# A change to a kernel

A Trainium2 kernel in raw Bass. Each change is traced through the code before it is run; then its result is given, and at the end why.

## The inputs

The reference program's inputs, by name, type and shape:

~~~text
x: float32 [64, 32, 512]
ctx_512: float32 [64, 257, 256]
L0_xattn_Wq: float32 [512, 512]
L0_xattn_Wkv: float32 [1024, 256]
L0_xattn_Wo: float32 [512, 512]
L0_attn_wq: float32 [512, 512]
L0_attn_w_down: float32 [512, 256]
L0_attn_wk_up: float32 [256, 512]
L0_attn_wv_up: float32 [256, 512]
L0_attn_wo: float32 [512, 512]
L0_ffn_Wr: float32 [512, 8]
L0_ffn_W1: float32 [8, 512, 768]
L0_ffn_W2: float32 [8, 768, 512]
L0_ffn_W3: float32 [8, 512, 768]
~~~

## The kernel

This version passes the check below. Parts that the changes do not touch are left out, as marked.

~~~python
from contextlib import ExitStack
import numpy as np
import concourse.bass as bass
from concourse import mybir
from concourse.alu_op_type import AluOpType as ALU
F32 = mybir.dt.float32
F32R = mybir.dt.float32r
I32 = mybir.dt.int32
U32 = mybir.dt.uint32
ACT = mybir.ActivationFunctionType
AX_X = mybir.AxisListType.X
P = 128
# ... lines 13 to 58 left out
def cross_attention(nc, x_in, ctx_in, Wq, Wkv, Wo, x_res, ident, quad_mask, vlast_dram, ahead,
# ... lines 60 to 65 left out
    NQ = C // P
    HD = 32
    BT = P // HD
    CH = 2
# ... lines 70 to 73 left out
    with ExitStack() as ctx:
        def sb(name, shape, dt=F32):
            return ctx.enter_context(nc.sbuf_tensor(name, shape, dt))
        def sem(name):
            return ctx.enter_context(nc.semaphore(name))
# ... lines 79 to 98 left out
        def statistics(dve, i):
# ... lines 100 to 104 left out
            dve.tensor_scalar(mv[:, 1:2], mv[:, 1:2], EPS, None, ALU.add).then_inc(v_ln, 1)
# ... lines 106 to 115 left out
        with ExitStack() as setup:
            def sbs(name, shape, dt=F32):
                return setup.enter_context(nc.sbuf_tensor(name, shape, dt))
# ... lines 119 to 138 left out
            n_split = sum(1 for j in jobs if j[2][1] is not None)
            with nc.Block() as block:
# ... lines 141 to 188 left out
                def _(act):
                    for n, (_load, blocks, (hi, _lo), width) in enumerate(jobs):
                        act.wait_ge(turned, n + 1)
                        act.copy(hi, psum[n % 6][:, 0:len(blocks) * width]).then_inc(hi_done, 1)
                    act.wait_ge(turned, len(jobs) + 1)
                    act.copy(Kl_hi[:].rearrange("p m b -> p (m b)"), psum[6][:, 0:NQ * B]).then_inc(hi_done, 1)
                    act.wait_ge(turned, len(jobs) + 2)
                    act.copy(vl_hi[:], psum[7][0:B, :]).then_inc(hi_done, 1)
# ... lines 197 to 242 left out
        with nc.Block() as block:
# ... lines 244 to 263 left out
            def transpose_z(pe, s, i, j):
                pe.wait_ge(z_got[j], 16 * i + 16)
                for k in range(KL):
                    for c in range(CH):
                        at = (k * CH + c) * P
                        mm = pe.transpose(bank_misc[:, at:at + P], z_in[:, j, c, k * P:(k + 1) * P], ident[:])
# ... lines 270 to 381 left out
            def own_heads(eng, i, j, hhs, done, pe_first):
                for hh in hhs:
                    r = slice(hh * HD, (hh + 1) * HD)
                    src = bank_o[r, :].rearrange("p (m q) -> p m q", m=NQ)[:, :, hh * HD:(hh + 1) * HD]
                    dst = OT[r, :, j * HD:(j + 1) * HD]
                    op = eng.copy(dst, src) if pe_first else eng.tensor_copy(dst, src)
                op.then_inc(done, 1)
            @block.scalar
            def _(act):
                def z_hi(s):
                    act.wait_ge(pe_T, s + 1)
                    act.copy(zT_hi[:].rearrange("p k c q -> p (k c q)"), bank_misc[:]).then_inc(a_T, 1)
                def x_out(i):
                    act.wait_ge(pe_X, i + 1)
                    act.copy(xnT[:].rearrange("p k q -> p (k q)"), bank_misc[:]).then_inc(a_X, 1)
# ... lines 397 to 400 left out
                def spread_hi(i):
                    act.wait_ge(a_Q, i + 1)
                    need(act, pe_S, 4 * BT * i)
                    for hh in range(4):
                        r = slice(hh * HD, (hh + 1) * HD)
                        op = act.copy(Q_hi[r, :, :, r], Qp[r, :].rearrange("p (m b t) -> p m b t", m=NQ, b=BT))
                    op.then_inc(a_Qh, 1)
                def pt_out(s):
                    act.wait_ge(pe_PT, 2 * s + 2)
                    act.copy(PT[:, 1].rearrange("p m q -> p (m q)"), bank_pt[1][:]).then_inc(a_PT, 1)
                    act.wait_ge(pe_PL, s + 1)
                    need(act, g_PL, s)
                    act.copy(pl_parts[:], bank_o[0:LAST_ROWS, 0:P]).then_inc(a_PL, 1)
                def ot_hi(i):
                    act.wait_ge(a_O, BT * i + BT)
                    act.wait_ge(v_O, BT * i + BT)
                    act.copy(OT_hi[:], OT[:]).then_inc(a_OT, 1)
# ... lines 418 to 426 left out
                def body(i, first, last):
                    for j in range(BT):
                        s = BT * i + j
                        some = not (first and j == 0)
                        for h in range(2):
                            act.wait_ge(pe_K, 2 * s + h + 1)
                            act.copy(K_hi[:, 2 * h:2 * h + 2, 0:LAST],
# ... lines 434 to 438 left out
                        for c in range(CH):
                            act.wait_ge(pe_V, 2 * s + c + 1)
                            act.copy(V[:, j % 2, c, :], bank_kv[c][:]).then_inc(a_V, 1)
# ... lines 442 to 464 left out
            def _(dve):
# ... lines 466 to 470 left out
                def spread_lo(i):
                    dve.wait_ge(a_Qh, i + 1)
                    for hh in range(4):
                        r = slice(hh * HD, (hh + 1) * HD)
# ... lines 475 to 477 left out
                def pt_out(s, i, j):
# ... lines 479 to 484 left out
                    low = slice(LO_ROW, LAST_ROWS)
# ... lines 486 to 495 left out
                def add_residual(i):
                    dve.wait_ge(pe_OP, i + 1)
                    dve.tensor_tensor(x_res[:, i, :], bank_misc[:], x_res[:, i, :], ALU.add).then_inc(v_OP, 1)
# ... lines 499 to 501 left out
                def body(i, first, last):
                    for j in range(BT):
# ... lines 504 to 521 left out
                        for m in range(NQ):
# ... lines 523 to 525 left out
                            dve.tensor_reduce(nmax[:, m:m + 1], bank_s[m][:, 0:NK], AX_X, ALU.max,
# ... lines 527 to 575 left out
    def done(self, op, name):
        assert self.names[self.next] == name, (name, self.names[self.next])
        self.next = (self.next + 1) % len(self.names)
        return op.then_inc(self.sem, 1)
    def wait(self, eng, i, name):
        need(eng, self.sem, len(self.names) * i + self.names.index(name) + 1)
def statistics(dve, steps, i, suffix, x, st6, mv, waiter):
    dve.memset(waiter[:], 0.0)
    steps.done(dve.bn_stats(st6[:], x), "stats" + suffix)
    steps.wait(dve, i, "stats" + suffix)
    dve.memset(waiter[:], 0.0)
    steps.done(dve.bn_aggr(mv[:], st6[:]), "aggr" + suffix)
    steps.wait(dve, i, "aggr" + suffix)
    steps.done(dve.tensor_scalar(mv[:, 1:2], mv[:, 1:2], EPS, None, ALU.add), "eps" + suffix)
def normalise(dve, steps, pool_steps, i, suffix, x, mv, rstd, out):
    pool_steps.wait(dve, i, "rstd" + suffix)
    steps.done(dve.tensor_scalar(out[:], x, mv[:, 0:1], rstd[:], ALU.subtract, ALU.mult), "xn" + suffix)
class SelfAttentionWeights:
    def __init__(self, nc, ctx, wq, w_down, wk_up, wv_up, wo, Wr, rope):
        def sb(name, shape):
            return ctx.enter_context(nc.sbuf_tensor(name, shape, F32))
        def rows(name, w):
            return sb(name, [P, w.shape[0] // P, w.shape[1]])
        self.q, self.down, self.k, self.v, self.o = (rows(*a) for a in (
            ("sa_wq", wq), ("sa_down", w_down), ("sa_wk", wk_up), ("sa_wv", wv_up), ("sa_wo", wo)))
        self.router = rows("sa_wr", Wr)
        self.rope = sb("rope_t", [P, 2, rope.shape[1] // 2])
        self.got = ctx.enter_context(nc.semaphore("sa_w_got"))
        self.loads = [(dst, src.rearrange("(k p) c -> p k c", p=P)) for dst, src in (
            (self.q, wq), (self.down, w_down), (self.k, wk_up), (self.v, wv_up), (self.o, wo), (self.router, Wr))]
        self.loads.append((self.rope, rope.rearrange("p (a d) -> p a d", a=2)))
    def load(self, sp):
        for dst, src in self.loads:
            sp.dma_start(dst[:], src).then_inc(self.got, 16)
    def wait(self, eng):
        eng.wait_ge(self.got, 16 * len(self.loads))
def self_attention_and_routing(nc, w, zeroed, ahead, finish, x_res, ident, xs_dram,
                               gate_w, row_all, pick_all, count, region, Tlen):
    n_tile, C = x_res.shape[1], x_res.shape[2]
    E = w.router.shape[2]
    L = w.down.shape[2]
    KC, KL, NQ, HD, BT = C // P, L // P, C // P, 32, P // Tlen
    NH = C // HD
    SCALE = HD ** -0.5
    assert HD == Tlen
    with ExitStack() as ctx:
        def sb(name, shape, dt=F32):
            return ctx.enter_context(nc.sbuf_tensor(name, shape, dt))
        def steps(name, names):
            return Steps(ctx.enter_context(nc.semaphore(name)), names)
        Wdown, Wg, rope_t = w.down, w.router, w.rope
        Wq_hi, Wq_lo = sb("sa_wq_hi", [P, KC, C], F32R), sb("sa_wq_lo", [P, KC, C], F32R)
        Wk_hi, Wk_lo = sb("sa_wk_hi", [P, KL, C], F32R), sb("sa_wk_lo", [P, KL, C], F32R)
        Wv_hi, Wv_lo = sb("sa_wv_hi", [P, KL, C], F32R), sb("sa_wv_lo", [P, KL, C], F32R)
        Wo_hi, Wo_lo = sb("sa_wo_hi", [P, KC, C], F32R), sb("sa_wo_lo", [P, KC, C], F32R)
        split_weights = [(w.k, Wk_hi, Wk_lo), (w.q, Wq_hi, Wq_lo), (w.v, Wv_hi, Wv_lo), (w.o, Wo_hi, Wo_lo)]
        below = sb("below", [P, P])
        ones = sb("ones", [P, P])
        rank8 = sb("rank8", [P, E])
        start8 = sb("start8", [P, E])
        mhalf = sb("sa_mhalf", [P, 1])
        xn, xnT = sb("sa_xn", [P, C]), sb("sa_xnT", [P, KC, P])
        xT_hi, xT_lo = sb("sa_xT_hi", [P, KC, P], F32R), sb("sa_xT_lo", [P, KC, P], F32R)
        latT_hi, latT_lo = sb("latT_hi", [P, KL, P], F32R), sb("latT_lo", [P, KL, P], F32R)
        qraw, kraw = sb("qraw", [P, C]), sb("kraw", [P, C])
        part_cos, part_sin = sb("part_cos", [P, C]), sb("part_sin", [P, C])
        qr, kr = sb("qr", [P, C]), sb("kr", [P, C])
        Vt = sb("Vt", [P, C])
        Qd = sb("Qd", [P, NQ, BT, P])
        KT = sb("sa_KT", [P, NQ, P])
        Ex, Pm = sb("Ex", [P, NQ * BT, Tlen]), sb("Pm", [P, NQ, P])
        mx, sm, ri = sb("mx", [P, NQ * BT]), sb("sm", [P, NQ * BT]), sb("ri", [P, NQ * BT])
        PTd = sb("PTd", [P, NQ, BT, P])
        OT_hi, OT_lo = sb("sa_OT_hi", [P, NQ, P], F32R), sb("sa_OT_lo", [P, NQ, P], F32R)
        xn2, xn2T = sb("xn2", [P, C]), sb("xn2T", [P, KC, P])
        st6, mv, rstd = sb("sa_st6", [P, 6]), sb("sa_mv", [P, 2]), sb("sa_rstd", [P, 1])
        st6b, mvb, rstdb = sb("sb_st6", [P, 6]), sb("sb_mv", [P, 2]), sb("sb_rstd", [P, 1])
        waiter, carrier = sb("sa_waiter", [P, 1]), sb("sa_carrier", [P, 1])
        lg, cand = sb("lg", [P, E]), sb("cand", [P, E])
        oh = sb("oh", [P, 2, E])
        best, top = sb("best", [P, 2]), sb("top", [P, 2])
        both, dest = sb("both", [P, E]), sb("dest", [P, E])
        prod, posf = sb("prod", [P, 2, E]), sb("posf", [P, 2])
        idx = sb("idx", [P, 2], U32)
        dl, ex = sb("dl", [P, 1]), sb("ex", [P, 2])
        bank = [ctx.enter_context(nc.psum_tensor(f"sa_bank{i}", [P, 512], F32)) for i in range(8)]
        c_set = ctx.enter_context(nc.semaphore("sa_c_set"))
        w_hi, w_lo = ctx.enter_context(nc.semaphore("sa_w_hi")), ctx.enter_context(nc.semaphore("sa_w_lo"))
        sent = ctx.enter_context(nc.semaphore("rows_sent"))
        pX, aX, vX = steps("pX", "XT"), steps("aX", "xnT hi"), steps("vX", "lo")
# ... lines 666 to 675 stand in the diff
        def has(i, k):
            return not isinstance(i, int) or i + k < n_tile
        def tiles(eng, body):
            for i in range(2):
                body(i)
            with eng.Fori(2, n_tile - 2) as i:
                body(i)
            for i in range(n_tile - 2, n_tile):
                body(i)
        bank_pv = [bank[b] for b in (6, 7, 4, 5)]
        def flat(t):
            return t[:].rearrange("p k c -> p (k c)")
        with nc.Block() as block:
            @block.sync
            def _(sp):
                ahead(sp)
            @block.tensor
            def _(pe):
                def A_turn(i):
                    vL.wait(pe, i, "xn")
                    aX.wait(pe, i - 1, "xnT")
                    aD.wait(pe, i - 3, "xt2")
                    for k in range(KC):
                        mm = pe.transpose(bank[0][:, k * P:(k + 1) * P], xn[:, k * P:(k + 1) * P], ident[:])
                    pX.done(mm, "XT")
                def A_q(i, half):
                    if half == 0:
                        aX.wait(pe, i, "hi")
                        vX.wait(pe, i, "lo")
                        vC.wait(pe, i - 2, "add")
                    for k in range(half * KC // 2, (half + 1) * KC // 2):
                        mm = product(pe, bank[1][:], (xT_hi[:, k, :], xT_lo[:, k, :]), (Wq_hi[:, k, :], Wq_lo[:, k, :]),
                                     k == 0, k == KC - 1)
                    if half == 1:
                        pA.done(mm, "Q")
                def A_lat(i):
                    aX.wait(pe, i, "xnT")
                    aA.wait(pe, i - 1, "kraw")
                    vD.wait(pe, i - 3, "cnt")
                    for m in range(KL):
                        for k in range(KC):
                            mm = pe.matmul(bank[2][:, m * P:(m + 1) * P], Wdown[:, k, m * P:(m + 1) * P],
                                           xnT[:, k, :], start=(k == 0), stop=(k == KC - 1))
                    pA.done(mm, "lat")
                def A_up(i, b, hi, lo, name):
                    for k in range(KL):
                        mm = product(pe, bank[b][:], (latT_hi[:, k, :], latT_lo[:, k, :]), (hi[:, k, :], lo[:, k, :]),
                                     k == 0, k == KL - 1)
                    pA.done(mm, name)
                def A_k(i):
                    aA.wait(pe, i, "latT")
                    vA.wait(pe, i, "latT")
                    A_up(i, 2, Wk_hi, Wk_lo, "K")
                def A_v(i):
                    aV.wait(pe, i - 1, "V")
                    vD.wait(pe, i - 2, "lg")
                    A_up(i, 3, Wv_hi, Wv_lo, "V")
                def C_turn(i):
                    vD.wait(pe, i, "xn2")
                    if has(i, 2):
                        aX.wait(pe, i + 2, "xnT")
                    for k in range(KC):
                        mm = pe.transpose(bank[0][:, k * P:(k + 1) * P], xn2[:, k * P:(k + 1) * P], ident[:])
                    pD.done(mm, "XT2")
                def C_gate(i):
                    aD.wait(pe, i, "xt2")
                    if has(i, 1):
                        aV.wait(pe, i + 1, "V")
                    for k in range(KC):
                        mm = pe.matmul(bank[3][:, 0:E], xn2T[:, k, :], Wg[:, k, :], start=(k == 0), stop=(k == KC - 1))
                    pD.done(mm, "G")
                def C_rank(i):
                    if has(i, 2):
                        aA.wait(pe, i + 2, "kraw")
                    vD.wait(pe, i, "both")
                    pe.matmul(bank[2][:, 0:E], below[:], both[:], start=True, stop=True)
                    pD.done(pe.matmul(bank[2][:, E:2 * E], ones[:], both[:], start=True, stop=True), "R")
                A_turn(0)
                A_lat(0)
                A_turn(1)
                pe.wait_ge(w_lo, 1)
                A_k(0)
                pe.wait_ge(w_lo, 2)
                A_q(0, 0)
                A_q(0, 1)
                pe.wait_ge(w_lo, 3)
                A_v(0)
                def body(i):
                    behind = not (isinstance(i, int) and i == 0)
                    gA.wait(pe, i, "qr")
                    vC.wait(pe, i - 1, "ov2")
                    for m in range(NQ):
                        mm = pe.transpose(bank[4][:, m * P:(m + 1) * P], qr[:, m * P:(m + 1) * P], ident[:])
                    pB.done(mm, "QT")
                    gA.wait(pe, i, "kr")
                    vC.wait(pe, i - 1, "ov3")
                    for m in range(NQ):
                        mm = pe.transpose(bank[5][:, m * P:(m + 1) * P], kr[:, m * P:(m + 1) * P], ident[:])
# ... lines 774 to 786 stand in the diff
                        C_turn(i - 1)
                    if has(i, 1):
                        A_lat(i + 1)
                    if behind:
                        C_gate(i - 1)
                    if has(i, 2):
                        A_turn(i + 2)
                    if has(i, 1):
                        A_k(i + 1)
                    vB.wait(pe, i, "prob")
                    for m in range(NQ):
                        mm = pe.transpose(bank[5][:, m * P:(m + 1) * P], Pm[:, m, :], ident[:])
                    pC.done(mm, "PT")
# ... lines 800 to 809 stand in the diff
                    if has(i, 1):
                        A_v(i + 1)
                    if behind:
                        C_rank(i - 1)
                    vC.wait(pe, i, "ov3")
                    if has(i, 1):
                        aA.wait(pe, i + 1, "qraw")
                    if isinstance(i, int) and i == 0:
                        pe.wait_ge(w_lo, 4)
                    for m in range(NQ):
                        mm = product(pe, bank[1][:], (OT_hi[:, m, :], OT_lo[:, m, :]), (Wo_hi[:, m, :], Wo_lo[:, m, :]),
                                     m == 0, m == NQ - 1)
                    pO.done(mm, "OP")
                tiles(pe, body)
                C_turn(n_tile - 1)
                C_gate(n_tile - 1)
                C_rank(n_tile - 1)
            def own(copy, dst, src, parts):
                for q in parts:
# ... lines 829 to 840 stand in the diff
                return bank_pv[m][rows[q], :].rearrange("p (b q) -> p b q", b=BT)[:, :, rows[q]]
            @block.scalar
            def _(act):
                def out(b, n=C):
                    return bank[b][:, 0:n].rearrange("p (k q) -> p k q", q=P)
                def weights_hi(n):
                    raw, hi, _lo = split_weights[n]
                    act.copy(flat(hi), flat(raw)).then_inc(w_hi, 1)
                def A_xnT(i):
                    pX.wait(act, i, "XT")
                    pA.wait(act, i - 1, "lat")
                    vX.wait(act, i - 1, "lo")
                    aX.done(act.copy(xnT[:], out(0)), "xnT")
                def A_hi(i):
                    aX.wait(act, i, "xnT")
                    pA.wait(act, i - 1, "Q")
                    aX.done(act.copy(xT_hi[:], xnT[:]), "hi")
                def A_qraw(i):
                    pA.wait(act, i, "Q")
                    gA.wait(act, i - 1, "q2")
                    aA.done(act.copy(qraw[:], bank[1][:]), "qraw")
                def A_lat(i):
                    pA.wait(act, i, "lat")
                    pA.wait(act, i - 1, "V")
                    aA.done(act.copy(latT_hi[:], out(2, L)), "latT")
                def A_kraw(i):
                    pA.wait(act, i, "K")
                    gA.wait(act, i - 1, "k2")
                    aA.done(act.copy(kraw[:], bank[2][:]), "kraw")
                def A_v(i):
                    pA.wait(act, i, "V")
                    pC.wait(act, i - 1, "PV3")
                    aV.done(act.copy(Vt[:], bank[3][:]), "V")
                def D_turn(i):
                    pD.wait(act, i, "XT2")
                    aD.done(act.copy(xn2T[:], out(0)), "xt2")
                def D_weight(i):
                    vD.wait(act, i, "dl")
                    aD.done(act.activation(ex[:, 0:1], dl[:], ACT.Exp), "ew")
                w.wait(act)
                A_xnT(0)
                weights_hi(0)
                A_lat(0)
                A_hi(0)
                weights_hi(1)
                A_xnT(1)
                A_kraw(0)
                weights_hi(2)
                A_qraw(0)
                A_v(0)
                A_hi(1)
                weights_hi(3)
                act.wait_ge(c_set, 8)
# ... lines 894 to 902 stand in the diff
                    aB.done(act.activation(Ex[:], Ex[:], ACT.Exp, scale=SCALE), "exp")
                    if has(i, 1):
                        A_lat(i + 1)
                    if has(i, 2):
                        A_xnT(i + 2)
# ... lines 908 to 914 stand in the diff
                        pC.wait(act, i, f"PV{m}")
                        if m == 0:
                            pO.wait(act, i - 1, "OP")
                        for half in range(2):
                            aC.done(own(act.copy, lambda q: head_out(OT_hi, m, q), lambda q: head_in(m, q),
                                        (2 * half, 2 * half + 1)), f"ov{m}" if half else f"half{m}")
                        if m == 1 and behind:
                            D_weight(i - 1)
                    if has(i, 2):
                        A_hi(i + 2)
                    if has(i, 1):
                        A_v(i + 1)
                tiles(act, body)
                D_turn(n_tile - 1)
                D_weight(n_tile - 1)
            @block.vector
            def _(dve):
                def weights_lo(n):
                    raw, hi, lo = split_weights[n]
                    dve.wait_ge(w_hi, n + 1)
                    dve.tensor_tensor(flat(lo), flat(raw), flat(hi).bitcast(F32), ALU.subtract).then_inc(w_lo, 1)
                def A_stats(i):
                    statistics(dve, vL, i, "", x_res[:, i, :], st6, mv, waiter)
                def A_norm(i):
                    pX.wait(dve, i - 1, "XT")
                    normalise(dve, vL, gL, i, "", x_res[:, i, :], mv, rstd, xn)
                def A_lat(i):
                    aA.wait(dve, i, "latT")
                    vA.done(dve.tensor_tensor(latT_lo[:], bank[2][:, 0:L].rearrange("p (k q) -> p k q", q=P),
                                              latT_hi[:].bitcast(F32), ALU.subtract), "latT")
                def A_lo(i):
                    aX.wait(dve, i, "hi")
                    vX.done(dve.tensor_tensor(xT_lo[:], xnT[:], xT_hi[:].bitcast(F32), ALU.subtract), "lo")
                def D_stats(i):
                    statistics(dve, vD, i, "2", x_res[:, i, :], st6b, mvb, waiter)
                def D_norm(i):
                    need(dve, sent, 32 * i)
                    normalise(dve, vD, gD, i, "2", x_res[:, i, :], mvb, rstdb, xn2)
                def D_choose(i):
                    pD.wait(dve, i, "G")
                    vD.done(dve.tensor_copy(lg[:], bank[3][:, 0:E]), "lg")
                    for n in range(2):
                        vD.wait(dve, i, "less" if n else "lg")
                        vD.done(dve.tensor_reduce(top[:, n:n + 1], lg[:], AX_X, ALU.max), f"top{n}")
                        vD.wait(dve, i, f"top{n}")
                        vD.done(dve.scalar_tensor_tensor(cand[:], lg[:], top[:, n:n + 1], rank8[:],
                                                         ALU.is_equal, ALU.mult), f"eq{n}")
                        vD.wait(dve, i, f"eq{n}")
                        vD.done(dve.tensor_reduce(best[:, n:n + 1], cand[:], AX_X, ALU.max), f"best{n}")
                        vD.wait(dve, i, f"best{n}")
                        vD.done(dve.tensor_scalar(oh[:, n, :], rank8[:], best[:, n:n + 1], None, ALU.is_equal), f"oh{n}")
                        vD.wait(dve, i, f"oh{n}")
                        if n == 0:
                            vD.done(dve.scalar_tensor_tensor(lg[:], oh[:, 0, :], -3e38, lg[:], ALU.mult, ALU.add), "less")
                    vD.done(dve.tensor_tensor(both[:], oh[:, 0, :], oh[:, 1, :], ALU.add), "both")
                    vD.done(dve.tensor_tensor(dl[:], top[:, 1:2], top[:, 0:1], ALU.subtract), "dl")
                def D_place(i):
                    aD.wait(dve, i, "ew")
                    vD.done(dve.tensor_scalar(ex[:, 1:2], ex[:, 0:1], 1.0, None, ALU.add), "e1")
                    vD.wait(dve, i, "e1")
                    vD.done(dve.reciprocal(gate_w[:, i, 0:1], ex[:, 1:2]), "w0")
                    vD.wait(dve, i, "w0")
                    vD.done(dve.tensor_tensor(gate_w[:, i, 1:2], ex[:, 0:1], gate_w[:, i, 0:1], ALU.mult), "w1")
                    pD.wait(dve, i, "R")
                    vD.done(dve.tensor_tensor(dest[:], bank[2][:, 0:E], count[:], ALU.add), "dest")
                    vD.wait(dve, i, "dest")
                    vD.done(dve.tensor_tensor(prod[:], oh[:], dest[:].unsqueeze(1).to_broadcast([P, 2, E]), ALU.mult), "prod")
                    vD.wait(dve, i, "prod")
                    vD.done(dve.tensor_reduce(posf[:], prod[:], AX_X, ALU.add), "pos")
                    vD.wait(dve, i, "pos")
                    need(dve, sent, 32 * i)
                    dve.tensor_copy(row_all[:, i, :], posf[:])
                    dve.tensor_copy(pick_all[:, i, :], oh[:].rearrange("p n e -> p (n e)"))
                    vD.done(dve.tensor_copy(idx[:], posf[:]), "idx")
                    vD.done(dve.tensor_tensor(count[:], bank[2][:, E:2 * E], count[:], ALU.add), "cnt")
                    vD.wait(dve, i, "cnt")
                A_stats(0)
                A_norm(0)
                w.wait(dve)
                A_stats(1)
                A_norm(1)
                weights_lo(0)
                A_lat(0)
                A_lo(0)
                weights_lo(1)
                weights_lo(2)
                A_lo(1)
                weights_lo(3)
                dve.wait_ge(c_set, 8)
# ... lines 1004 to 1010 stand in the diff
                        A_stats(i + 2)
                    if behind:
# ... lines 1013 to 1022 stand in the diff
                    aB.wait(dve, i, "exp")
                    vB.done(dve.tensor_reduce(sm[:], Ex[:], AX_X, ALU.add), "sum")
                    if has(i, 1):
                        A_lat(i + 1)
                    vB.wait(dve, i, "sum")
                    vB.done(dve.reciprocal(ri[:], sm[:]), "rec")
                    vB.wait(dve, i, "rec")
# ... lines 1030 to 1036 stand in the diff
                        for q in range(4):
                            if q % 2 == 0:
                                aC.wait(dve, i, f"ov{m}" if q else f"half{m}")
                            op = dve.tensor_tensor(head_out(OT_lo, m, q), head_in(m, q), head_out(OT_hi, m, q).bitcast(F32),
                                                   ALU.subtract)
                        vC.done(op, f"ov{m}")
                    if behind:
                        D_place(i - 1)
                    if has(i, 2):
                        A_lo(i + 2)
                    pO.wait(dve, i, "OP")
                    vC.done(dve.tensor_tensor(x_res[:, i, :], bank[1][:], x_res[:, i, :], ALU.add), "add")
                    vC.wait(dve, i, "add")
                tiles(dve, body)
                D_stats(n_tile - 1)
                D_norm(n_tile - 1)
                D_choose(n_tile - 1)
                D_place(n_tile - 1)
                finish(dve)
            @block.gpsimd
            def _(pool):
                pool.memset(mhalf[:], -0.5).then_inc(c_set, 1)
                pool.memset(ones[:], 1.0).then_inc(c_set, 1)
                pool.wait_ge(c_set, 2)
                def power(steps_in, steps_out, i, suffix, mv_, rstd_):
                    steps_in.wait(pool, i, "eps" + suffix)
                    steps_in.wait(pool, i - 1, "xn" + suffix)
                    steps_out.done(pool.tensor_tensor(rstd_[:], mv_[:, 1:2], mhalf[:], ALU.pow), "rstd" + suffix)
                def rotate(i, name, src, out, out_name, used):
                    aA.wait(pool, i, name + "raw")
                    if name == "k":
                        gA.wait(pool, i - 1, "qr")
                    else:
                        gA.wait(pool, i, "kr")
                    heads = "p (h d) -> p h d"
                    gA.done(pool.tensor_tensor(part_cos[:].rearrange(heads, h=NH), src[:].rearrange(heads, h=NH),
                                               rope_t[:, 0, :].unsqueeze(1).to_broadcast([P, NH, HD]), ALU.mult), name + "1")
                    pair = "p (h f e) -> p h f e"
                    for e in range(2):
                        op = pool.tensor_tensor(
                            part_sin[:].rearrange(pair, h=NH, e=2)[:, :, :, e],
                            src[:].rearrange(pair, h=NH, e=2)[:, :, :, 1 - e],
                            rope_t[:, 1, :].rearrange("p (f e) -> p f e", e=2)[:, :, e].unsqueeze(1)
                            .to_broadcast([P, NH, HD // 2]), ALU.mult)
                    gA.done(op, name + "2")
                    gA.wait(pool, i, name + "2")
                    pB.wait(pool, i - 1, used)
                    gA.done(pool.tensor_tensor(out[:], part_cos[:], part_sin[:], ALU.add), out_name)
                def send(i):
                    vD.wait(pool, i, "idx")
                    pool.tensor_tensor(carrier[:], mhalf[:], mhalf[:], ALU.add)
                    for n in range(2):
                        pool.indirect_dma_start(xs_dram, bass.IndirectOffsetOnAxis(ap=idx[:, n:n + 1], axis=0),
                                                xn2[:], None).then_inc(sent, 16)
                power(vL, gL, 0, "", mv, rstd)
                power(vL, gL, 1, "", mv, rstd)
                pool.memset(Qd[:], 0.0).then_inc(c_set, 1)
                pool.memset(PTd[:], 0.0).then_inc(c_set, 1)
                pool.iota(rank8[:], pattern=[[-1, E]], base=E, channel_multiplier=0,
                          allow_small_or_imprecise_dtypes=True).then_inc(c_set, 1)
                pool.iota(start8[:], pattern=[[region, E]], base=0, channel_multiplier=0,
                          allow_small_or_imprecise_dtypes=True).then_inc(c_set, 1)
                pool.wait_ge(c_set, 6)
                pool.tensor_copy(count[:], start8[:]).then_inc(c_set, 1)
                pool.affine_select(out=below[:], in_=ones[:], compare_op=ALU.is_ge, fill=0.0, base=-1,
                                   pattern=[[1, P]], channel_multiplier=-1).then_inc(c_set, 1)
                w.wait(pool)
                zeroed(pool)
                rotate(0, "k", kraw, kr, "kr", "KT")
                rotate(0, "q", qraw, qr, "qr", "QT")
                pool.wait_ge(c_set, 8)
                def body(i):
# ... lines 1109 to 1112 left out
                    if has(i, 1):
                        rotate(i + 1, "k", kraw, kr, "kr", "KT")
                        rotate(i + 1, "q", qraw, qr, "qr", "QT")
# ... lines 1116 to 1121 left out
class TileTable:
    def __init__(self, nc, ctx, E, n_tile, n_work, rows, region, most, cols):
        def sb(name, shape, dt=F32):
            return ctx.enter_context(nc.sbuf_tensor(name, shape, dt))
        self.E, self.n_work, self.rows, self.region = E, n_work, rows, region
        self.n_step = n_step = most // rows
# ... lines 1128 to 1136 left out
    def constants(self, pool):
# ... lines 1138 to 1140 left out
        pool.iota(self.level[:], pattern=[[self.rows, self.n_step]], base=0, channel_multiplier=0, **imprecise).then_inc(cs, 1)
# ... lines 1142 to 1146 left out
    def scratch(self, nc, ctx, n_pick):
        def sb(name, shape):
            return ctx.enter_context(nc.sbuf_tensor(name, shape, F32))
# ... lines 1150 to 1161 left out
    def fill(self, dve, count):
# ... lines 1163 to 1175 left out
        chain(dve.tensor_reduce(n_t[:], cmp[:], AX_X, ALU.add))
        chain(dve.tensor_scalar(n_t[:, 0:1], n_t[:, 0:1], 1.0, None, ALU.max))
        chain(dve.tensor_tensor(trip[:], each_e(n_t, E), self.upto[:], ALU.mult))
        chain(dve.tensor_reduce(incl[:], trip[:], AX_X, ALU.add))
        chain(dve.tensor_tensor(past[:], each_e(incl, n_work),
                                ks[:].unsqueeze(2).to_broadcast([P, n_work, E]), ALU.is_le))
        chain(dve.tensor_reduce(ek[:], past[:], AX_X, ALU.add))
        chain(dve.tensor_tensor(pastv[:], past[:], each_e(incl, n_work), ALU.mult))
        chain(dve.tensor_reduce(first[:], pastv[:], AX_X, ALU.max))
# ... lines 1185 to 1187 left out
        chain(dve.tensor_scalar(d1[:], d2[:], float(self.rows), None, ALU.mult))
        chain(dve.scalar_tensor_tensor(d3[:], ek[:], float(self.region), d1[:], ALU.mult, ALU.add))
# ... lines 1190 to 1192 left out
    def find_rows(self, dve, row_all, pick_all, gate_w):
# ... lines 1194 to 1198 left out
        chain(dve.tensor_scalar(shift[:], shift[:], float(self.rows), None, ALU.mult))
# ... lines 1200 to 1202 left out
        chain(dve.tensor_reduce(move[:], moved[:], AX_X, ALU.add))
        chain(dve.tensor_tensor(posf[:].rearrange("p i n -> p (i n)"),
                                row_all[:].rearrange("p i n -> p (i n)"), move[:], ALU.add))
# ... lines 1206 to 1209 left out
        for late in range(2):
            for n in range(2):
                chain(dve.tensor_tensor(share[:, :, n], gate_w[:, :, n], less[:, :, n ^ late], ALU.mult))
            chain(dve.tensor_reduce(self.weight[late][:], share[:], AX_X, ALU.add))
class WeightSlot:
# ... lines 1215 to 1219 left out
    def load(self, sp, W1, W3, W2, e):
        cols = slice(self.c * self.pair * P, (self.c + 1) * self.pair * P)
# ... lines 1222 to 1225 left out
def experts(nc, W1, W3, W2, xs_dram, ys_dram, tiles, find_rows, x_res, first_slot, n_work, rows, ident):
# ... lines 1227 to 1232 left out
    CH = rows // P
    W = PAIR * P
    n_rows = xs_dram.shape[0]
    with ExitStack() as ctx:
        def sb(name, shape, dt=F32):
            return ctx.enter_context(nc.sbuf_tensor(name, shape, dt))
        def steps(name, names):
            return Steps(ctx.enter_context(nc.semaphore(name)), names)
# ... lines 1241 to 1244 left out
        xT_hi, xT_lo = sb("xT_hi", [P, KC, rows], F32R), sb("xT_lo", [P, KC, rows], F32R)
        sl, af = sb("sl", [P, 2, rows]), sb("af", [P, 2, rows])
        a_hi, a_lo = sb("a_hi", [P, 2, rows], F32R), sb("a_lo", [P, 2, rows], F32R)
# ... lines 1248 to 1251 left out
        bank = [ctx.enter_context(nc.psum_tensor(f"mo_bank{i}", [P, 512], F32)) for i in range(6)]
        bank_hg, bank_y, bank_x = bank[0:2], bank[2:4], bank[4:6]
# ... lines 1254 to 1261 left out
        pM = steps("pM", "HG0 HG1 Y0 HG2 Y1 HG3 Y2 HG4 Y3 HG5 Y4 Y5")
        pX = steps("pX", "XT")
        pieces = [(c, q) for c in range(NS) for q in range(3)]
        aM, aX = steps("aM", "s0 s1 s2 s3 s4 s5 y"), steps("aX", "x0 x1")
        aW, vW = (steps(n, " ".join(f"p{c}{q}" for c, q in pieces)) for n in ("aW", "vW"))
        vM, vX = steps("vM", " ".join(f"m{j} h{j} a{j}" for j in range(NH)) + " y"), steps("vX", "x0 x1")
# ... lines 1268 to 1274 left out
        with nc.Block() as block:
            @block.sync
            def _(sp):
                def load(k):
                    if isinstance(k, int) and k == 0:
                        e, row = 0, 0
                    else:
                        e = sp.value_load(table[0:1, 0, bass.ds(k, 1)], min_val=0, max_val=E - 1)
                        row = sp.value_load(table[0:1, 1, bass.ds(k, 1)], min_val=0, max_val=n_rows - rows)
                    pX.wait(sp, k - 1, "XT")
                    sp.dma_start(xg[:], xs_dram[bass.ds(row, rows), :].rearrange("(c p) w -> p c w", p=P)).then_inc(x_got, 16)
# ... lines 1286 to 1289 left out
                def store(k):
                    aM.wait(sp, k, "y")
                    vM.wait(sp, k, "y")
                    sp.dma_start(ys_dram[bass.ds(k * rows, rows), :].rearrange("(c p) w -> p c w", p=P), ysb[:]).then_inc(y_put, 16)
# ... lines 1294 to 1301 left out
            def _(pe):
# ... lines 1303 to 1310 left out
                def hg(k, j):
# ... lines 1312 to 1320 left out
                    for a in range(2):
                        for q in range(KC):
                            mm = product(pe, bank_hg[j % 2][:, a * rows:(a + 1) * rows],
# ... lines 1324 to 1350 left out
            def _(act):
                def split(k, c, q):
# ... lines 1353 to 1355 left out
                    aW.done(act.copy(hi, raw), f"p{c}{q}")
                def x_hi(k):
# ... lines 1358 to 1360 left out
                    for c in range(CH):
                        aX.done(act.copy(xT_hi[:, :, c * P:(c + 1) * P],
# ... lines 1363 to 1366 left out
                def body(k, first, last):
                    for j in range(NH):
# ... lines 1369 to 1373 left out
                        aM.done(act.activation(sl[:, j % 2, :], bank_hg[j % 2][:, 0:rows], ACT.Silu), f"s{j}")
# ... lines 1375 to 1381 left out
                    aM.done(act.copy(ysb[:, 0, :], bank_y[0][:]), "y")
# ... lines 1383 to 1387 left out
            def _(dve):
# ... lines 1389 to 1398 left out
                def add_early(i):
                    dve.wait_ge(early_got[i], 16)
                    dve.scalar_tensor_tensor(x_res[:, i, :], early[:, i % RING, :], tiles.weight[0][:, i:i + 1],
                                             x_res[:, i, :], ALU.mult, ALU.add).then_inc(early_in, 1)
# ... lines 1403 to 1405 left out
                def body(k, first, last):
                    for j in range(NH):
                        u = j % 2
                        aM.wait(dve, k, f"s{j}")
                        vM.done(dve.tensor_tensor(af[:, u, :], bank_hg[u][:, rows:2 * rows], sl[:, u, :], ALU.mult), f"m{j}")
# ... lines 1411 to 1437 left out
            def _(pool):
                pool.wait_ge(rows_found, 1)
                pool.wait_ge(y_put, 16 * (n_work - 1))
                for i in range(n_tile):
                    need(pool, early_in, i - RING + 1)
                    need(pool, carried, i)
                    pool.tensor_tensor(carrier[:], one[:], one[:], ALU.add).then_inc(carried, 1)
                    pool.indirect_dma_start(early[:, i % RING, :], None, ys_dram[0:(n_work - 1) * rows, :],
                                            bass.IndirectOffsetOnAxis(ap=tiles.pos[0][:, i:i + 1], axis=0)
                                            ).then_inc(early_got[i], 16)
def combine(nc, x_res, ys_dram, pos, weight, out):
    n_tile, C = x_res.shape[1], x_res.shape[2]
    with ExitStack() as ctx:
# ... lines 1451 to 1455 left out
        with nc.Block() as block:
# ... lines 1457 to 1462 left out
            def _(dve):
                for i in range(n_tile):
                    dve.wait_ge(got[i], 16)
                    dve.scalar_tensor_tensor(x_res[:, i, :], late[:, i, :], weight[:, i:i + 1], x_res[:, i, :],
                                             ALU.mult, ALU.add).then_inc(added, 1)
# ... lines 1468 to 1473 left out
def perceiver_block(nc, x, ctx_512, xWq, xWkv, xWo, wq, w_down, wk_up, wv_up, wo, Wr, W1, W2, W3, rope, out):
# ... lines 1475 to 1478 left out
    rows = 2 * P
    region = n_tok + rows
    n_work = (2 * n_tok - E) // rows + E
    xs = nc.dram_tensor("xs", (E * region + rows, C), F32).ap()
    ys = nc.dram_tensor("ys", (n_work * rows, C), F32).ap()
    v_last = nc.dram_tensor("v_last_rows", (B, 2, C), F32).ap()
    with ExitStack() as ctx:
        def sb(name, shape, dt=F32):
            return ctx.enter_context(nc.sbuf_tensor(name, shape, dt))
# ... lines 1488 to 1498 left out
        tiles = TileTable(nc, ctx, E, n_tile, n_work, rows, region, n_tok, C)
# ... lines 1500 to 1511 left out
        experts(nc, W1, W3, W2, xs, ys, tiles, lambda dve: tiles.find_rows(dve, row_all, pick_all, gate_w), x_res,
                first_slot, n_work, rows, ident)
# ... lines 1514 to 1533 left out
~~~

## The check

Each version is built for the chip and then run in the instruction-level simulator with its race detector on. The run must end, and the outputs must be finite and agree with the reference within bounds. A version can fail by a data race, a semaphore race, a deadlock, NaN or inf, wrong values, a read of memory that it has not written, or a refusal by the build. The simulator fills memory that was never written with NaN and refuses most reads of bytes that still belong to an earlier tile. The race detector takes semaphore waits and drains, with what follows from them, as order. Queue order serves between TensorE's matmuls and transposes, except in the row-tile case below; on another engine it does not order a compute instruction's write after an earlier compute instruction's read, whatever the distance. It also counts as data races, when nothing orders them, two engines on one PSUM bank and 32-partition quadrant, reads included; two matmuls from different row tiles of one tiling mode into one bank and quadrant; and two Pool instructions in which different Q7 cores both read or both write the same 16 partitions, the cores being counted from each operand's start partition. A wait on an engine's compute instruction covers its earlier compute instructions. Most reads of SBUF or PSUM bytes last written under another tensor's name are refused, padding included.

## Change 1, to the kernel above

~~~diff
--- before.py
+++ after.py
@@ -666,10 +666,10 @@
         pA, aA, aV, vA = steps("pA", "lat K Q V"), steps("aA", "latT kraw qraw"), steps("aV", "V"), steps("vA", "latT")
         vL, gL = steps("vL", "stats aggr eps xn"), steps("gL", "rstd")
         gA = steps("gA", "k1 k2 kr q1 q2 qr")
-        pB, aB, vB = steps("pB", "QT KT S"), steps("aB", "q kt exp"), steps("vB", "q mx sub sum rec prob")
+        pB, aB, vB = steps("pB", "QT KT S"), steps("aB", "q0 kt q exp"), steps("vB", "q0 q mx sub sum rec prob")
         pC, pO, pD = steps("pC", "PT PV0 PV1 PV2 PV3"), steps("pO", "OP"), steps("pD", "XT2 G R")
-        aC, aD = steps("aC", "pt " + " ".join(f"half{m} ov{m}" for m in range(NQ))), steps("aD", "xt2 ew")
-        vC = steps("vC", "pt ov0 ov1 ov2 ov3 add")
+        aC, aD = steps("aC", "pt0 pt " + " ".join(f"half{m} ov{m}" for m in range(NQ))), steps("aD", "xt2 ew")
+        vC = steps("vC", "pt0 pt ov0 ov1 ov2 ov3 add")
         vD = steps("vD", "stats2 aggr2 eps2 xn2 lg top0 eq0 best0 oh0 less top1 eq1 best1 oh1 both dl e1 w0 w1 "
                          "dest prod pos idx cnt")
         gD = steps("gD", "rstd2")
@@ -774,13 +774,13 @@
                     pB.done(mm, "KT")
                     if has(i, 1):
                         A_q(i + 1, 0)
-                    aB.wait(pe, i, "q")
-                    vB.wait(pe, i, "q")
-                    aB.wait(pe, i, "kt")
                     for m in range(NQ):
+                        if m % 2 == 0:
+                            aB.wait(pe, i, "q" if m else "kt")
+                            vB.wait(pe, i, "q" if m else "q0")
                         for b in range(BT):
                             at = (m * BT + b) * Tlen
-                            mm = pe.matmul(bank[4][:, at:at + Tlen], Qd[:, m, b, :],
+                            mm = pe.matmul(bank[6][:, at:at + Tlen], Qd[:, m, b, :],
                                            KT[:, m, b * Tlen:(b + 1) * Tlen], start=True, stop=True)
                     pB.done(mm, "S")
                     if behind:
@@ -800,10 +800,10 @@
                     if has(i, 1):
                         A_q(i + 1, 1)
                     aV.wait(pe, i, "V")
-                    aC.wait(pe, i, "pt")
-                    vC.wait(pe, i, "pt")
                     for m in range(NQ):
-                        vC.wait(pe, i - 1, f"ov{m}")
+                        if m % 2 == 0:
+                            aC.wait(pe, i, "pt" if m else "pt0")
+                            vC.wait(pe, i, "pt" if m else "pt0")
                         mm = pe.matmul(bank_pv[m][:], Vt[:, m * P:(m + 1) * P],
                                        PTd[:, m].rearrange("p b q -> p (b q)"), start=True, stop=True)
                         pC.done(mm, f"PV{m}")
@@ -829,12 +829,13 @@
                     op = copy(dst(q), src(q))
                 return op
             rows = [slice(q * HD, (q + 1) * HD) for q in range(4)]
-            def split_q(copy, parts):
-                return own(copy, lambda q: Qd[rows[q], :, :, rows[q]],
-                           lambda q: bank[4][rows[q], :].rearrange("p (m b t) -> p m b t", m=NQ, b=BT), parts)
-            def split_p(copy, parts):
-                return own(copy, lambda q: PTd[rows[q], :, q, :],
-                           lambda q: bank[5][rows[q], :].rearrange("p (m q) -> p m q", m=NQ), parts)
+            halves = (slice(0, NQ // 2), slice(NQ // 2, NQ))
+            def split_q(copy, parts, ms):
+                return own(copy, lambda q: Qd[rows[q], ms, :, rows[q]],
+                           lambda q: bank[4][rows[q], :].rearrange("p (m b t) -> p m b t", m=NQ, b=BT)[:, ms], parts)
+            def split_p(copy, parts, ms):
+                return own(copy, lambda q: PTd[rows[q], ms, q, :],
+                           lambda q: bank[5][rows[q], :].rearrange("p (m q) -> p m q", m=NQ)[:, ms], parts)
             def head_out(t, m, q):
                 return t[rows[q], m, :].rearrange("p (b t) -> p b t", b=BT)
             def head_in(m, q):
@@ -894,9 +895,10 @@
                 def body(i):
                     behind = not (isinstance(i, int) and i == 0)
                     pB.wait(act, i, "QT")
-                    aB.done(split_q(act.copy, (0, 1, 2)), "q")
+                    aB.done(split_q(act.copy, (0, 1, 2), halves[0]), "q0")
                     pB.wait(act, i, "KT")
                     aB.done(act.copy(KT[:], out(5)), "kt")
+                    aB.done(split_q(act.copy, (0, 1, 2), halves[1]), "q")
                     if behind:
                         D_turn(i - 1)
                     vB.wait(act, i, "sub")
@@ -908,7 +910,8 @@
                     if has(i, 1):
                         A_kraw(i + 1)
                     pC.wait(act, i, "PT")
-                    aC.done(split_p(act.copy, (0, 1)), "pt")
+                    aC.done(split_p(act.copy, (0, 1), halves[0]), "pt0")
+                    aC.done(split_p(act.copy, (0, 1), halves[1]), "pt")
                     if has(i, 1):
                         A_qraw(i + 1)
                     for m in range(NQ):
@@ -1004,7 +1007,8 @@
                 def body(i):
                     behind = not (isinstance(i, int) and i == 0)
                     pB.wait(dve, i, "QT")
-                    vB.done(split_q(dve.tensor_copy, (3,)), "q")
+                    vB.done(split_q(dve.tensor_copy, (3,), halves[0]), "q0")
+                    vB.done(split_q(dve.tensor_copy, (3,), halves[1]), "q")
                     if behind:
                         D_stats(i - 1)
                     if has(i, 2):
@@ -1013,10 +1017,10 @@
                         D_norm(i - 1)
                     pB.wait(dve, i, "S")
                     group = "p (g k) -> p g k"
-                    vB.done(dve.tensor_reduce(mx[:], bank[4][:].rearrange(group, k=Tlen), AX_X, ALU.max), "mx")
+                    vB.done(dve.tensor_reduce(mx[:], bank[6][:].rearrange(group, k=Tlen), AX_X, ALU.max), "mx")
                     vB.wait(dve, i, "mx")
                     vB.wait(dve, i - 1, "prob")
-                    vB.done(dve.tensor_tensor(Ex[:], bank[4][:].rearrange(group, k=Tlen),
+                    vB.done(dve.tensor_tensor(Ex[:], bank[6][:].rearrange(group, k=Tlen),
                                               mx[:].unsqueeze(2).to_broadcast([P, NQ * BT, Tlen]), ALU.subtract), "sub")
                     if has(i, 2):
                         A_norm(i + 2)
@@ -1030,7 +1034,8 @@
                     vB.done(dve.tensor_tensor(Pm[:].rearrange("p m (b k) -> p (m b) k", k=Tlen), Ex[:],
                                               ri[:].unsqueeze(2).to_broadcast([P, NQ * BT, Tlen]), ALU.mult), "prob")
                     pC.wait(dve, i, "PT")
-                    vC.done(split_p(dve.tensor_copy, (2, 3)), "pt")
+                    vC.done(split_p(dve.tensor_copy, (2, 3), halves[0]), "pt0")
+                    vC.done(split_p(dve.tensor_copy, (2, 3), halves[1]), "pt")
                     if behind:
                         D_choose(i - 1)
                     for m in range(NQ):
~~~

### Trace

1. The hunks, in order.
- Hunk 1: step names. `aB` becomes "q0 kt q exp", `vB` gains "q0", and `aC` and `vC` gain "pt0".
- Hunk 2: the TensorE score loop waits per half, and the scores move from `bank[4]` to `bank[6]`.
- Hunk 3: the PV loop waits per half on `aC` and `vC`, and `vC.wait(pe, i - 1, f"ov{m}")` is removed.
- Hunk 4: `split_q` and `split_p` take a slice `ms` of the `m` axis.
- Hunks 5 and 6: ScalarE issues q0, kt, q, then pt0, pt.
- Hunks 7 to 9: VectorE issues q0, q, reads the scores from `bank[6]`, then issues pt0, pt.

2. Name order. `done` asserts the name order for each `Steps` object. ScalarE emits q0, kt, q, exp on `aB`, and pt0, pt, half0, ov0 and so on on `aC`. VectorE emits q0, q, mx, sub, sum, rec, prob on `vB`, and pt0, pt, ov0 to ov3, add on `vC`. All four match the lists. `wait` computes `len(self.names) * i + index + 1`, so the counts follow the new lengths: `aB` 4, `vB` 7, `aC` 10, `vC` 7 per tile. The body of `need` is left out.

3. Shapes. The names PV0 to PV3 give NQ = 4, so C = 512, and Tlen = 32 gives BT = 4. `Qd[rows[q], ms, :, rows[q]]` is [32, 2, 4, 32]. The source is 512 columns viewed as m=4, b=4, t=32 and sliced `[:, ms]`, also [32, 2, 4, 32]. `PTd[rows[q], ms, q, :]` and its source are both [32, 2, 128]. Both halves together cover the bytes the old copies covered. Start partitions remain 0, 32, 64, 96, and the PSUM operands are fp32 reads on ScalarE and VectorE.

4. Score matmuls, reads of `Qd` and `KT`.
- m=0,1 wait `aB` "kt" (4i+2) and `vB` "q0" (7i+1). A wait on an engine's compute instruction covers its earlier compute instructions, so "kt" covers ScalarE's q0.
- m=2,3 wait `aB` "q" (4i+3) and `vB` "q" (7i+2).
- Tile 0 needs 2, 1, then 3, 2. Tile 5 needs 22, 36, then 23, 37.
- While m=0,1 read `Qd[:, 0:2]`, the second-half copies write `Qd[..., 2:4, ...]`, which are disjoint bytes.
- The next tile's writes to `Qd` follow `pB.wait(act, i, "QT")`, and QT(i+1) comes after S(i) on TensorE, so that wait covers those reads.

5. Who last used `bank[6]` before S(i)? `bank_pv = [bank[b] for b in (6, 7, 4, 5)]`, so PV0(i-1) wrote it. Its readers are the ScalarE copies half0 and ov0 and the VectorE subtraction ov0. Before the KT transposes TensorE runs `vC.wait(pe, i - 1, "ov3")`, which covers VectorE's ov0(i-1). VectorE's ov0 itself followed `aC.wait(dve, i, "ov0")` at q=2, so ScalarE's reads are ordered too. For i=0 there is no earlier use in this block. The sixteen matmuls write columns `at` = 0, 32, up to 480, each with `start=True, stop=True`. The Trainium skill, "PSUM — Partial Sum Buffer", states that such a flag clears bits and not data, so neighbouring columns keep their results.

6. Does PV0(i) overwrite the scores too early? The readers of `bank[6]` are mx(i) and sub(i) on VectorE, after `pB.wait(dve, i, "S")`. TensorE passes `vB.wait(pe, i, "prob")` before the PT transposes, and prob follows sub, so both reads end before PV0(i). ScalarE reads `bank[6]` only after `pC.wait(act, i, "PV0")`, and VectorE's read of quadrants 0,1 follows "half0" while ScalarE works on quadrants 2,3.

7. `bank[4]` now holds the QT data until the "q" copies end. ScalarE reads quadrants 0 to 2 and VectorE reads quadrant 3, so they share no bank × quadrant. S(i) no longer writes there, so it can overlap the second-half reads. The next writer is PV2(i), and TensorE has already waited on `aB` "q" and `vB` "q" at m=2 of the score loop. QT(i+1) waits `vC` "ov2"(i), which itself follows `aC` "ov2".

8. `bank[5]` sequence: KT(i), the kt copy, PT(i), the pt0 and pt reads, PV3(i).
- PT(i) follows the wait on "kt".
- Does PV3 collide with the second-half reads? At m=2 TensorE waits `aC` "pt" (10i+2) and `vC` "pt" (7i+2), which precedes PV2 and PV3.
- PV0 and PV1 run after "pt0" only, but they write banks 6 and 7 and read `PTd[:, 0]` and `PTd[:, 1]`, which pt0 wrote on both engines.
- ScalarE reads quadrants 0,1 and VectorE reads quadrants 2,3.

9. The removed wait `vC.wait(pe, i - 1, f"ov{m}")` kept PV m (i) behind the reads of `bank_pv[m]` from tile i-1. The earlier `vC.wait(pe, i - 1, "ov3")` in the same body, and `vC.wait(pe, i, "ov3")` before OP in the previous body, ask for 7(i-1)+6. That is at least the value of every ov m. For tile 3 it is 20, against 17 to 20. Bank 7 is thereby covered as well.

10. Writes to `PTd` for tile i+1 follow `pC.wait(..., "PT")`. PT(i+1) is later on TensorE than PV3(i), so the matmul reads are covered. The off-diagonal zeros come from the Pool memsets, ordered by `wait_ge(c_set, 8)`, and no new byte is read unwritten.

11. Neighbours on the same engine. ScalarE's q0 and q write disjoint `m` slices with the `KT` copy between them, and none reads another's output. The same holds for pt0 and pt on both engines. The write of `mx` after sub(i-1) is ordered through S(i), which follows TensorE's wait on prob(i-1).

12. Deadlock?
- ScalarE's "q" now sits behind `pB.wait(act, i, "KT")`. TensorE issues KT before it waits on `aB`.
- `A_q(i + 1, 0)` lies between them and needs `aX` hi(i+1), `vX` lo(i+1) and `vC` add(i-1). All of these come from body i-1, or from the prologue for i=0.
- VectorE's q0 and q need only QT, and pt0 and pt need only PT.
- In the last tile the `has` guards drop `done` calls on other semaphores only, so no cycle forms.
- Each semaphore keeps one incrementing engine, and the waits use the same formula inside `Fori`.

13. Weighing. No fault was found in the printed lines. The riskiest new access is S(i) writing `bank[6]`, shared with PV0. It is closed on one side by `vC.wait(pe, i - 1, "ov3")` and on the other by `vB.wait(pe, i, "prob")`. The next riskiest is PV3 into `bank[5]`, closed by the "pt" waits at m=2. The forecast is that the version passes.

Verdict before the run: it passes the check (chance of passing: 91 in 100).

### Result

The version passed the check.

## Why change 1 passed

A near version failed with a data race:

~~~text
PsumBankConflict: PSUM bank conflict (core 0): PE WRITE(sa_bank4) and the earlier Activation READ(sa_bank4) both use PSUM bank 4, partitions 0-31, and nothing orders them: the earlier instruction is Activation instruction #976 and engine PE is only synchronized with Activation instructions through #975.
Prior Instruction I-3806 : ACT TensorCopy out=[dt.float32@Qd_set+1024:[[2048, 32], [128, 8], [1, 32]]] in=[dt.float32@sa_bank4_set+256:[[512, 32], [1, 256]]] 
[cut]
~~~

From that version to this one:

~~~diff
--- before.py
+++ after.py
@@ -775,12 +775,11 @@
                     if has(i, 1):
                         A_q(i + 1, 0)
-                    aB.wait(pe, i, "kt")
                     for m in range(NQ):
                         if m % 2 == 0:
-                            aB.wait(pe, i, "q" if m else "q0")
+                            aB.wait(pe, i, "q" if m else "kt")
                             vB.wait(pe, i, "q" if m else "q0")
                         for b in range(BT):
                             at = (m * BT + b) * Tlen
-                            mm = pe.matmul(bank[4][:, at:at + Tlen], Qd[:, m, b, :],
+                            mm = pe.matmul(bank[6][:, at:at + Tlen], Qd[:, m, b, :],
                                            KT[:, m, b * Tlen:(b + 1) * Tlen], start=True, stop=True)
                     pB.done(mm, "S")
@@ -806,5 +805,4 @@
                             aC.wait(pe, i, "pt" if m else "pt0")
                             vC.wait(pe, i, "pt" if m else "pt0")
-                        vC.wait(pe, i - 1, f"ov{m}")
                         mm = pe.matmul(bank_pv[m][:], Vt[:, m * P:(m + 1) * P],
                                        PTd[:, m].rearrange("p b q -> p (b q)"), start=True, stop=True)
@@ -1020,8 +1018,8 @@
                     pB.wait(dve, i, "S")
                     group = "p (g k) -> p g k"
-                    vB.done(dve.tensor_reduce(mx[:], bank[4][:].rearrange(group, k=Tlen), AX_X, ALU.max), "mx")
+                    vB.done(dve.tensor_reduce(mx[:], bank[6][:].rearrange(group, k=Tlen), AX_X, ALU.max), "mx")
                     vB.wait(dve, i, "mx")
                     vB.wait(dve, i - 1, "prob")
-                    vB.done(dve.tensor_tensor(Ex[:], bank[4][:].rearrange(group, k=Tlen),
+                    vB.done(dve.tensor_tensor(Ex[:], bank[6][:].rearrange(group, k=Tlen),
                                               mx[:].unsqueeze(2).to_broadcast([P, NQ * BT, Tlen]), ALU.subtract), "sub")
                     if has(i, 2):
~~~

The exposed place was the score output. With per-half waits, the matmuls for m=0,1 start after `aB` "kt" and `vB` "q0", while the second-half `split_q` copies may still be reading `bank[4]`. Writing the scores with `pe.matmul(bank[6][:, at:at + Tlen], ...)`, and reading them there for "mx" and "sub", keeps the score matmuls out of that bank.

The near version kept `bank[4]`. Its message names a ScalarE copy from `sa_bank4_set+256` into `Qd_set+1024`, which is `halves[1]` (2×128 columns in, 2×512 elements out) on partitions 0-31. TensorE was synchronized only through #975, likely the "kt" copy. The colliding write is likely an m=0 score matmul. The m=0,1 matmuls write columns 0 to 255, and the copy reads 256 to 511.

The deciding rule is that two engines on one bank and quadrant need an order even at disjoint columns. The message applies it, and the Trainium skill, "PSUM — Partial Sum Buffer", agrees. The original kernel also wrote scores into `bank[4]`, protected by `aB.wait(pe, i, "q")` and `vB.wait(pe, i, "q")` ahead of every score matmul.

`bank[6]` is also PV0's output. `vC.wait(pe, i - 1, "ov3")` orders the earlier readers before the scores. `vB.wait(pe, i, "prob")` orders "mx" and "sub" before PV0. A chip run is not run.

The trace in hindsight. Step 7 decided it: the scores left `bank[4]`, so they may overlap the second-half reads. The near version failed at exactly that overlap. Steps 5 and 6 closed both sides of the new sharing of `bank[6]` with PV0.



Step 13 ranked `bank[6]` and `bank[5]` as the riskiest accesses and did not list the `bank[4]` overlap. Steps 2, 5 and 12 rested on the left-out body of `need`, including its handling of tile i-1 at i=0. Step 3 inferred NQ = 4 from the names PV0 to PV3. The message's 2048-element `Qd` row confirms that shape, and the pass settles the `need` doubt for the simulator.

To carry over. When a wait on a PSUM evacuation is split so that matmuls start after only part of the copy, check which bank those matmuls write: the bank and quadrant still being read conflicts even at disjoint columns. If the output moves to another bank, find the waits that order that bank's previous readers and its next writer.
